# A change to a kernel

A Trainium2 kernel in raw Bass. Each change is traced through the code before it is run; then its result is given, and at the end why.

## The inputs

From the reference program:

~~~python
kernel_name = 'mk_gnn_ffn_d1_gnn_r8_e10ea5'
~~~

The reference program's inputs, by name, type and shape:

~~~text
x: float32 [3750, 256]
src: int32 [120000]
dst: int32 [120000]
edge_type_8: int32 [120000]
L0_gnn_conv_weights: float32 [8, 4, 256, 64]
L0_gnn_attn_l: float32 [8, 4, 64]
L0_gnn_attn_r: float32 [8, 4, 64]
L0_gnn_h_bias: float32 [256]
L0_ffn_Wr: float32 [256, 8]
L0_ffn_br: float32 [8]
L0_ffn_ln_g: float32 [8, 256]
L0_ffn_ln_b: float32 [8, 256]
L0_ffn_W1: float32 [8, 256, 1024]
L0_ffn_b1: float32 [8, 1024]
L0_ffn_W2: float32 [8, 1024, 256]
L0_ffn_b2: float32 [8, 256]
~~~

## The kernel

This version passes the check below. Parts that the changes do not touch are left out, as marked.

~~~python
from contextlib import ExitStack
import numpy as np
import concourse.bass as bass
import concourse.mybir as mybir
F32 = mybir.dt.float32
I32 = mybir.dt.int32
U32 = mybir.dt.uint32
ALU = mybir.AluOpType
ACT = mybir.ActivationFunctionType
AX = mybir.AxisListType
P = 128
N_NODES = 3750
N_EDGES = 120000
D = 256
HEADS = 4
HD = D // HEADS
RELS = 8
EXPERTS = 8
HID = 1024
TILES = -(-N_NODES // P)
ROWS = TILES * P
KD = D // P
KH = HID // P
FW = D + HEADS
UNIT = 128
BLK = 2
EBLOCKS = -(-N_EDGES // (BLK * UNIT))
CHUNK_ROWS = (EBLOCKS + 1) * BLK
PAIRS = EBLOCKS + TILES - 1
GB = 16
GU = GB * BLK
assert GU * HEADS == P
SIZES = [GB] * ((PAIRS - 18) // GB) + [10, 8]
GROUPS = len(SIZES)
BASES = [sum(SIZES[:g]) for g in range(GROUPS)]
assert sum(SIZES) == PAIRS and all(n % 2 == 0 and 0 < n <= GB for n in SIZES)
QUAD = 4
BIG = 1.0e38
EPS = 1e-5
SLOPE = 0.2
LBP = 67
LBJ = EBLOCKS // LBP
assert LBP * LBJ == EBLOCKS
SLOT_TILE = 256
SLOT_TILES = (2 * ROWS + EXPERTS * (SLOT_TILE - 1)) // SLOT_TILE
SLOTS = SLOT_TILES * SLOT_TILE
# ... lines 47 to 52 left out
C_W = C_SLOT + SLOT_TILES
# ... lines 54 to 71 left out
def pair_numbers():
    n = np.full((GROUPS, GB), PAIRS, np.float32)
    for g in range(GROUPS):
        n[g, :SIZES[g]] = BASES[g] + np.arange(SIZES[g])
    return np.broadcast_to(n.reshape(1, GROUPS * GB), (TILES - 1, GROUPS * GB))
class Chain:
    def __init__(self, eng, sem):
        self.eng, self.sem, self.base, self.n = eng, sem, 0, 0
    def start(self, base):
        self.base, self.n = base, 0
    def __call__(self, ins):
        ins.then_inc(self.sem, 1)
        self.n += 1
        self.eng.wait_ge(self.sem, self.base + self.n)
def wait_apart(pool, sem, value, carrier):
    pool.wait_ge(sem, value)
    pool.sem_inc(carrier, 1)
# ... lines 89 to 96 left out
def node_stage(nc, sb, x, conv, conv_t, attn, edges, numbers_dram, feats, slots_x, cst_dram):
    with ExitStack() as ctx:
        def t(name, shape, dt=F32):
            return ctx.enter_context(nc.sbuf_tensor(name, shape, dt))
        def sem(name):
            return ctx.enter_context(nc.semaphore(name))
        W = D + 2 * HEADS
        BUFS = 3
        BATCHES = ((0, 6), (6, 18), (18, TILES))
# ... lines 106 to 128 left out
        psF = ctx.enter_context(nc.psum_tensor("psF", [P, BUFS, 2, 512], F32))
        psT = ctx.enter_context(nc.psum_tensor("psT", [P, 512], F32))
        psW = ctx.enter_context(nc.psum_tensor("psW", [P, 512], F32))
# ... lines 132 to 138 left out
        xh_ready, xT_ready, xT_copied = sem("xh_ready"), sem("xT_ready"), sem("xT_copied")
# ... lines 140 to 143 left out
        xs, er_sb, cst, acc = sb["xs"], sb["er"], sb["cst"], sb["acc"]
# ... lines 145 to 149 left out
        def on_act(n):
            return n < 16 or n % 2 == 0
        def act_done(n):
            return sum(on_act(m) for m in range(n + 1))
        def dve_done(n):
            return n + 1 - act_done(n)
        def evacuate(eng, copy, mine, done, i):
# ... lines 157 to 159 left out
            for n in range(4 * i, 4 * i + 4):
# ... lines 161 to 165 left out
                copy(er_sb[:, i].rearrange("p (h r) -> p r h", r=RELS)[:, 2 * pair:2 * pair + 2],
                     psF[:, n % BUFS, :, FW:W]).then_inc(done, 1)
        with nc.Block() as block:
            @block.sync
            def _(sp):
                sp.dma_start(attn_c[:], attn.rearrange("(k p) a -> p k a", p=P)).then_inc(attn_in, 16)
                sp.dma_start(cst[:], cst_dram).then_inc(cst_in, 16)
                for k in range(KD):
                    sp.dma_start(wt[:, k].rearrange("p r c -> p (r c)"), conv_t[k * P:(k + 1) * P, :]).then_inc(wt_in, 16)
                lo, hi = BATCHES[0]
                sp.dma_start(xs[:, lo:hi], x_tiles[:, lo:hi]).then_inc(x_in[0], 16)
                for k in range(KD):
                    sp.dma_start(wext[:, k, :, 0:D], conv[k * P:(k + 1) * P, :].rearrange("p (r c) -> p r c", r=RELS)).then_inc(w_in, 16)
                for b, (lo, hi) in enumerate(BATCHES[1:], 1):
                    sp.dma_start(xs[:, lo:hi], x_tiles[:, lo:hi]).then_inc(x_in[b], 16)
                with nc.allow_non_contiguous_dma("one word of each edge block"):
                    sp.dma_start(last_i[:], last_of).then_inc(last_in, 16)
                sp.dma_start(numbers[:], numbers_dram).then_inc(last_in, 16)
                for i in range(TILES):
                    sp.wait_ge(copied_act, act_done(4 * i + 3))
                    if dve_done(4 * i + 3):
                        sp.wait_ge(copied_dve, dve_done(4 * i + 3))
                    sp.dma_start(feats_tiles[i * P:(i + 1) * P, :],
                                 frow[:, i % 2].rearrange("p r w -> p (r w)")).then_inc(row_stored[i % 2], 16)
                    if i == 2:
                        sp.wait_ge(acc_zero, 1)
                        sp.dma_start(slots_x.rearrange("(k p) f -> p k f", p=P),
                                     acc[:, 0:1, 0:D].to_broadcast([P, SLOTS // P, D])).then_inc(slots_zero, 16)
                for q in range(2):
                    sp.wait_ge(row_stored[q], 16 * (TILES // 2))
                sp.wait_ge(slots_zero, 16)
            @block.gpsimd
            def _(pool):
                pool.memset(acc[:], 0.0).then_inc(acc_zero, 1)
            @block.vector
            def _(dve):
# ... lines 202 to 210 left out
                def scales(b):
                    lo, hi = BATCHES[b]
                    dve.wait_ge(std_ready, b + 1)
                    step(dve.reciprocal(rstd[:, lo:hi], std[:, lo:hi]))
                def normalise(i):
                    if i >= 2:
                        dve.wait_ge(xT_ready, i - 1)
                    dve.tensor_scalar(xh[:, i % 2], xs[:, i], mean[:, i:i + 1], rstd[:, i:i + 1],
                                      ALU.subtract, ALU.mult).then_inc(xh_ready, 1)
                def count_blocks():
                    dve.wait_ge(last_in, 32)
                    step(dve.tensor_copy(last_f[:], last_i[:].rearrange("p j o -> p (j o)")))
                    step(dve.tensor_tensor(below[:], last_f[:].unsqueeze(2).to_broadcast([LBP, LBJ, steps]),
                                           cst[0:LBP, C_THR:C_THR + steps].unsqueeze(1).to_broadcast([LBP, LBJ, steps]),
                                           ALU.is_lt))
                    dve.tensor_reduce(belows[:], below[:].rearrange("p j d -> p d j"), AX.X, ALU.add).then_inc(counts_ready, 1)
                def pass_pairs():
                    dve.wait_ge(counted, 1)
                    step(dve.tensor_tensor(stair[:], psW[0:steps, 0:1], cst[0:steps, C_NUMBER:C_NUMBER + 1], ALU.add))
                    dve.tensor_scalar(passed[:], numbers[:], stair[:], None, ALU.is_gt).then_inc(passed_ready, 1)
                def place_pairs():
                    dve.wait_ge(placed, 1)
                    flat = sb["pair_tile"][:].rearrange("p g b -> p (g b)")
# ... lines 234 to 273 left out
            def _(act):
                def deviation(b):
                    lo, hi = BATCHES[b]
                    act.wait_ge(var_ready, b + 1)
                    act.activation(std[:, lo:hi], std[:, lo:hi], ACT.Sqrt, bias=eps[:]).then_inc(std_ready, 1)
                deviation(0)
                deviation(1)
                for i in range(TILES):
                    act.wait_ge(xT_ready, i + 1)
                    act.copy(xT[:, i % 2].rearrange("p k c -> p (k c)"), psT[:, 0:D]).then_inc(xT_copied, 1)
                    if i == 1:
                        deviation(2)
                    evacuate(act, act.copy, on_act, copied_act, i)
            @block.tensor
            def _(pe):
                def turn(i):
                    pe.wait_ge(xh_ready, i + 1)
                    if i >= 1:
                        pe.wait_ge(xT_copied, i)
                    for k in range(KD):
                        ins = pe.transpose(psT[:, k * P:(k + 1) * P], xh[:, i % 2, k * P:(k + 1) * P], ident)
                    ins.then_inc(xT_ready, 1)
                pe.wait_ge(attn_ready, 1)
                pe.wait_ge(wt_in, 16 * KD)
                for k in range(KD):
                    for r in range(RELS):
                        at = k * 64 + r * 2 * HEADS
                        for c in range(KD):
                            ins = pe.matmul(psW[:, at:at + 2 * HEADS], wt[:, c, r, k * P:(k + 1) * P],
                                            attn_d[:, c, 2 * r:2 * r + 2].rearrange("p a h -> p (a h)"),
                                            start=c == 0, stop=c == KD - 1)
                ins.then_inc(fold_ready, 1)
                turn(0)
                pe.wait_ge(w_in, 16 * KD)
                pe.wait_ge(w_ready, 1)
                for i in range(TILES):
                    pe.wait_ge(xT_copied, i + 1)
                    for pair in range(4):
                        n = 4 * i + pair
                        if n >= BUFS:
                            if on_act(n - BUFS):
                                pe.wait_ge(copied_act, act_done(n - BUFS))
                            else:
                                pe.wait_ge(copied_dve, dve_done(n - BUFS))
                        for j in range(2):
                            for k in range(KD):
                                ins = pe.matmul(psF[:, n % BUFS, j, 0:W], xT[:, i % 2, k], wext[:, k, 2 * pair + j],
                                                start=k == 0, stop=k == KD - 1)
                        ins.then_inc(pair_ready, 1)
                        if pair == 1 and i + 1 < TILES:
                            turn(i + 1)
                    if i == PLAN0 - 2:
                        pe.wait_ge(counts_ready, 1)
                        pe.matmul(psW[0:steps, 0:2], belows[:], ones[:, 0:2], start=True, stop=True).then_inc(counted, 1)
                    if i == PLAN0:
                        pe.wait_ge(passed_ready, 1)
                        pe.matmul(psW[:, 0:GROUPS * GB], ones[0:steps, :], passed[:], start=True, stop=True).then_inc(placed, 1)
def edge_stage(nc, sb, edges, feats):
    with ExitStack() as ctx:
        def t(name, shape, dt=F32):
            return ctx.enter_context(nc.sbuf_tensor(name, shape, dt))
        def psum(name, shape):
            return ctx.enter_context(nc.psum_tensor(name, shape, F32))
        def sem(name):
            return ctx.enter_context(nc.semaphore(name))
        cst, acc, er_sb, pair_tile, pair_row = sb["cst"], sb["acc"], sb["er"], sb["pair_tile"], sb["pair_row"]
# ... lines 340 to 370 left out
        BANKS = 3
# ... lines 372 to 375 left out
        psP = psum("psP", [P, BANKS, 512])
        S_ET, S_LV, S_YZ, S_PHI, S_DT = 0, 128, 288, 352, 356
        SLOTS_Q = GU // QUAD
        LAG = 3
        PQ = QUAD // BLK
        meta_in = [sem("meta_in0"), sem("meta_in1")]
        gath_in = [sem("gath_in0"), sem("gath_in1")]
# ... lines 383 to 386 left out
        exp_ready, scaled, sum_ready, sum_used = sem("exp_ready"), sem("scaled"), sem("sum_ready"), sem("sum_used")
# ... lines 388 to 390 left out
        edge_rows = edges.rearrange("t h c e -> (t h) (c e)")
        def quads(g):
            if not isinstance(g, int):
                return SLOTS_Q
            return SIZES[g] // PQ if 0 <= g < GROUPS else 0
        def pairs_before(g):
            return BASES[g] if isinstance(g, int) else g * GB
        def quads_before(g):
            return BASES[g] // PQ if isinstance(g, int) else g * SLOTS_Q
        def landed(g, q):
            if isinstance(g, int):
                return 16 * BLK * sum(SIZES[q:g + 1:2])
            return 8 * BLK * GB * g + 16 * BLK * GB - 8 * BLK * GB * q
        def each_period(eng, body, first, last_loop):
            for g in range(first):
                body(g, g % 2)
            loops = (last_loop + 1 - first) // 2
            with eng.Fori(0, loops) as i:
                for k in range(2):
                    body(i * 2 + (first + k), (first + k) % 2)
            for g in range(first + 2 * loops, GROUPS):
                body(g, g % 2)
        def there(g):
            return not isinstance(g, int) or 0 <= g < GROUPS
        LAST_LOOP = GROUPS - 4
        with nc.Block() as block:
            @block.sync
            def _(sp):
                def load_meta(g, q):
                    for b in range(GB):
                        r = sp.value_load(pair_row[0:1, bass.ds(g, 1), b], min_val=0, max_val=(CHUNK_ROWS - BLK) * HEADS)
                        sp.dma_start(meta[b * BLK * HEADS:(b + 1) * BLK * HEADS, q],
                                     edge_rows[bass.ds(r, BLK * HEADS), :]).then_inc(meta_in[q], 16)
                load_meta(0, 0)
                load_meta(1, 1)
                def period(g, q):
                    if there(g + 2):
                        sp.wait_ge(rows_ready, g + 1)
                        load_meta(g + 2, q)
                each_period(sp, period, 1, LAST_LOOP)
            @block.gpsimd
            def _(pool):
                def gather_features(g, q, reuse=True):
                    wait_apart(pool, idx_ready, g + 1, carrier)
                    for j in range(quads(g)):
                        if reuse:
                            wait_apart(pool, sum_ready, pairs_before(g - 2) + PQ * j + PQ, carrier)
                        for u in range(j * QUAD, (j + 1) * QUAD):
                            pool.indirect_dma_start(gath[:, q, u], None, feats,
                                                    bass.IndirectOffsetOnAxis(ap=idxT[:, q, u:u + 1], axis=0)).then_inc(gath_in[q], 16)
                each_period(pool, lambda g, q: gather_features(g, q, not isinstance(g, int) or g >= 2), 2, GROUPS - 3)
            @block.vector
            def _(dve):
                step = Chain(dve, v_step)
                def meta_rows(g, q):
                    dve.wait_ge(meta_in[q], 8 * GB * g + 16 * GB - 8 * GB * q)
                    dst, src, typ = (meta[:, q, k * UNIT:(k + 1) * UNIT] for k in range(3))
                    dve.scalar_tensor_tensor(rows[:, 0], src, float(RELS), typ, ALU.mult, ALU.add)
                    dve.tensor_copy(rows[:, 2], typ)
                    dve.tensor_scalar(rows[:, 1], dst, sb["tile_off"][:, bass.ds(g, 1)], None, ALU.add).then_inc(rows_ready, 1)
                    dve.wait_ge(rows_ready, g + 1)
                    dve.tensor_scalar(cat[:, q, 2:4], rows[:, 1, 0:UNIT:UNIT - 1], 64.0, sb["tile_of"][:, bass.ds(g, 1)],
                                      ALU.mult, ALU.add)
                    dve.tensor_copy(cat[:, q, 4:5], rows[:, 1, 0:1])
                    dve.memset(reset[:, q, 0:UNIT + 1:UNIT], 0.0)
                    step(dve.tensor_tensor(reset[:, q, 1:UNIT], rows[:, 1, 1:UNIT], rows[:, 1, 0:UNIT - 1], ALU.not_equal))
                    dve.tensor_scalar(reset[:, q, 1:UNIT], reset[:, q, 1:UNIT], -BIG, None, ALU.mult)
                def meta_columns(g, q):
                    dve.wait_ge(rowsT_ready, g + 1)
                    step(dve.tensor_tensor(typeT[:, q], psS[:, 2 * P:3 * P:HEADS].unsqueeze(2).to_broadcast([P, GU, RELS]),
                                           iota8.unsqueeze(1).to_broadcast([P, GU, RELS]), ALU.is_equal))
                    dve.tensor_copy(idxT[:, q], psS[:, 0:P:HEADS])
                    dve.tensor_scalar(ndlT[:, q], psS[:, P:2 * P:HEADS], -1.0, None, ALU.mult).then_inc(idx_ready, 1)
                def pick_right(g, q):
                    dve.wait_ge(er_done, quads_before(g) + quads(g))
                    all4 = er_all[:].rearrange("p (u h r) -> p u h r", u=GU, r=RELS)
                    step(dve.tensor_tensor(all4, psE[:].rearrange("p b (u h r) -> p (b u) h r", r=RELS, h=HEADS),
                                           typeT[:, q].unsqueeze(2).to_broadcast([P, GU, HEADS, RELS]), ALU.mult))
                    step(dve.tensor_reduce(er_e[:], all4, AX.X, ALU.add))
                def logits(g, q):
                    dve.wait_ge(gath_in[q], landed(g, q))
                    e0 = e_sb[:, 0].rearrange("p (u h) -> p u h", h=HEADS)
                    step(dve.tensor_tensor(e0, gath[:, q, :, D:FW], er_e[:], ALU.add))
                    dve.scalar_tensor_tensor(e_sb[:, 1], e_sb[:, 0], SLOPE, e_sb[:, 0], ALU.mult, ALU.max).then_inc(e_ready, 1)
                def chunk_maxima(g, q):
                    fwd, bwd = reset[:, q, 0:UNIT], reset[:, q, UNIT:0:-1]
                    dve.wait_ge(eT_ready, g + 1)
                    step(dve.tensor_tensor_scan(seg[:, 0], fwd, psS[:, S_ET:S_ET + UNIT], -BIG, ALU.add, ALU.max))
                    step(dve.tensor_tensor_scan(seg[:, 1, ::-1], bwd, seg[:, 0, ::-1], -BIG, ALU.add, ALU.max))
                    step(dve.tensor_copy(cat[:, q, 0:2], seg[:, 1, 0:UNIT:UNIT - 1]))
                    dve.tensor_tensor(spread[:], cat[:, q].unsqueeze(2).to_broadcast([P, 5, GU]),
                                      masku.unsqueeze(1).to_broadcast([P, 5, GU]), ALU.mult).then_inc(spread_ready, 1)
                def chain_maxima(g, q):
                    lf, ll, kf, kl, fp = (psS[0:HEADS, S_LV + k * GU:S_LV + (k + 1) * GU] for k in range(5))
                    k_last, r_last = lv[:, 0], lv[:, 1]
                    go_on, no_go, single, both, m_first, tail = (lv[:, k] for k in range(2, 8))
                    used = SIZES[g] * BLK if isinstance(g, int) else GU
                    dve.wait_ge(lv_ready, g + 1)
                    step(dve.tensor_copy(k_last[:, 1:GU + 1], kl))
                    dve.tensor_scalar(first_hot[:], iota[0:HEADS, :], fp[:, 0:1], None, ALU.is_equal)
                    step(dve.tensor_tensor(go_on[:, 0:GU], kf, k_last[:, 0:GU], ALU.is_equal))
                    dve.tensor_tensor(single[:, 0:GU], kf, k_last[:, 1:GU + 1], ALU.is_equal)
                    step(dve.tensor_scalar(no_go[:, 0:GU], go_on[:, 0:GU], 1.0, BIG, ALU.subtract, ALU.mult))
                    step(dve.tensor_scalar(single[:, 0:GU], single[:, 0:GU], 1.0, BIG, ALU.subtract, ALU.mult))
                    step(dve.tensor_tensor(both[:, 0:GU], no_go[:, 0:GU], single[:, 0:GU], ALU.min))
                    step(dve.tensor_tensor_scan(r_last[:, 1:GU + 1], both[:, 0:GU], ll, r_last[:, 0:1], ALU.add, ALU.max))
                    step(dve.tensor_tensor(m_first[:, 0:GU], r_last[:, 0:GU], no_go[:, 0:GU], ALU.add))
                    step(dve.tensor_tensor(m_first[:, 0:GU], m_first[:, 0:GU], lf, ALU.max))
                    dve.tensor_copy(tail[:, GU - 1:GU], r_last[:, GU:GU + 1])
                    step(dve.tensor_tensor(tail[:, 0:GU - 1], m_first[:, 1:GU], no_go[:, 1:GU], ALU.add))
                    step(dve.tensor_tensor(tail[:, 0:GU - 1], tail[:, 0:GU - 1], r_last[:, 1:GU], ALU.max))
                    step(dve.tensor_tensor_scan(yz[:, 1, ::-1], both[:, GU:0:-1], tail[:, GU - 1::-1], -BIG, ALU.add, ALU.max))
                    step(dve.tensor_tensor(yz[:, 0], yz[:, 1], single[:, 0:GU], ALU.add))
                    step(dve.tensor_tensor(yz[:, 0], yz[:, 0], m_first[:, 0:GU], ALU.max))
                    step(dve.tensor_tensor(phi_log[:], r_last[:, 0:1], yz[:, 0, 0:1], ALU.subtract))
                    step(dve.tensor_tensor(phi_log[:], phi_log[:], go_on[:, 0:1], ALU.mult))
                    dve.tensor_scalar(phi_diag[:], ident[0:HEADS, 0:HEADS], phi_log[:], None, ALU.mult).then_inc(yz_ready, 1)
                    dve.tensor_copy(k_last[:, 0:1], k_last[:, used:used + 1])
                    step(dve.tensor_copy(r_last[:, 0:1], r_last[:, used:used + 1]))
                def shifts(g, q):
                    fwd, bwd = reset[:, q, 0:UNIT], reset[:, q, UNIT:0:-1]
                    dve.wait_ge(yzT_ready, g + 1)
                    step(dve.tensor_tensor(yz_all[:], psS[:, S_YZ:S_YZ + 2 * GU].rearrange("p (y u) -> p y u", y=2),
                                           masku.unsqueeze(1).to_broadcast([P, 2, GU]), ALU.mult))
                    step(dve.tensor_reduce(yz_col[:], yz_all[:], AX.X, ALU.add))
                    step(dve.tensor_tensor_scan(seg[:, 0], fwd, seg[:, 1], yz_col[:, 0:1], ALU.add, ALU.max))
                    step(dve.tensor_tensor_scan(seg[:, 1, ::-1], bwd, seg[:, 0, ::-1], yz_col[:, 1:2], ALU.add, ALU.max))
                    dve.tensor_tensor(dn[:], psS[:, S_ET:S_ET + UNIT], seg[:, 1], ALU.subtract).then_inc(dn_ready, 1)
                def tile_acc(g, b):
                    d = dve.value_load(pair_tile[0:1, bass.ds(g, 1), b], min_val=0, max_val=TILES - 1)
                    return acc[:, bass.ds(d, 1), :].rearrange("p a w -> p (a w)")
                def scale(g, q, j):
                    if j >= quads(g):
                        return
                    feat = gath[:, q, j * QUAD:(j + 1) * QUAD, 0:D].rearrange("p u (h d) -> p u h d", h=HEADS)
                    alpha = psA[:, j * QUAD * HEADS:(j + 1) * QUAD * HEADS].rearrange("p (u h) -> p u h", h=HEADS)
                    dve.tensor_tensor(feat, feat, alpha.unsqueeze(3).to_broadcast([P, QUAD, HEADS, HD]),
                                      ALU.mult).then_inc(scaled, 1)
                def add(g, j):
                    if j >= quads(g):
                        return
                    for b in range(PQ * j, PQ * j + PQ):
                        into = tile_acc(g, b)
                        dve.wait_ge(sum_ready, pairs_before(g) + b + 1)
                        dve.tensor_tensor(into, into, psP[:, b % BANKS, 0:FW], ALU.add).then_inc(sum_used, 1)
                        dve.wait_ge(sum_used, pairs_before(g) + b + 1)
                def carry_over(g):
                    into = tile_acc(g, 0)
                    dve.tensor_tensor(into[:, D:FW], into[:, D:FW], phi[:], ALU.mult)
                    feat = into[:, 0:D].rearrange("p (h d) -> p h d", h=HEADS)
                    step(dve.tensor_tensor(feat, feat, phi[:].unsqueeze(2).to_broadcast([P, HEADS, HD]), ALU.mult))
                dve.memset(lv[:, 0, 0:1], -1.0)
                step(dve.memset(lv[:, 1, 0:1], -BIG))
                step(dve.memset(lv[:, 5, GU:GU + 1], 0.0))
                meta_rows(0, 0)
                meta_columns(0, 0)
                meta_rows(1, 1)
                meta_columns(1, 1)
                pick_right(0, 0)
                STEPS = 29
                prologue = []
                def period(g, q):
                    if not isinstance(g, int) or g == LAST_LOOP + 1:
                        if not prologue:
                            prologue.append(step.base + step.n)
                        step.start(prologue[0] + (g - 1) * STEPS)
                    before = g - 1
                    logits(g, q)
                    add(before, 2)
                    scale(before, 1 - q, 4)
                    chunk_maxima(g, q)
                    add(before, 3)
                    scale(before, 1 - q, 5)
                    chain_maxima(g, q)
                    add(before, 4)
                    scale(before, 1 - q, 6)
                    scale(before, 1 - q, 7)
                    shifts(g, q)
                    add(before, 5)
                    add(before, 6)
                    dve.wait_ge(exp_ready, g + 1)
                    scale(g, q, 0)
                    if there(g + 2):
                        meta_rows(g + 2, q)
                    add(before, 7)
                    carry_over(g)
                    scale(g, q, 1)
                    if there(g + 2):
                        meta_columns(g + 2, q)
                    add(g, 0)
                    scale(g, q, 2)
                    add(g, 1)
                    scale(g, q, 3)
                    if there(g + 1):
                        pick_right(g + 1, 1 - q)
                    assert isinstance(g, int) or step.n == STEPS, step.n
                each_period(dve, period, 1, LAST_LOOP)
                last, q = GROUPS - 1, (GROUPS - 1) % 2
                for j in range(2, SLOTS_Q):
                    add(last, j)
                    scale(last, q, j + 2)
            @block.scalar
            def _(act):
                def one_hot(g, q, j):
                    if j >= quads(g):
                        return
                    if j == 0:
                        act.wait_ge(idx_ready, g + 1)
                    if not isinstance(g, int) or g >= 2:
                        act.wait_ge(sum_ready, pairs_before(g - 2) + PQ * j + PQ)
                    for k in range(QUAD):
                        u = j * QUAD + k
                        ins = act.activation(square[:, j % 2, k], iota, ACT.Square, bias=ndlT[:, q, u:u + 1])
                    ins.then_inc(squared, 1)
                    act.wait_ge(squared, quads_before(g) + j + 1)
                    act.activation(hot[:, q, j * QUAD:(j + 1) * QUAD], square[:, j % 2], ACT.Relu, bias=1.0,
                                   scale=-1.0).then_inc(hot_ready, 1)
                def copy(g, j):
                    if j >= quads(g):
                        return
                    act.wait_ge(hotT_ready, quads_before(g) + j + 1)
                    act.copy(hotT[:, j % 2], psOT[:]).then_inc(hotT_copied, 1)
                def both(g, q, js):
                    for j in js:
                        one_hot(g, q, j)
                        if j:
                            copy(g, j - 1)
                both(0, 0, range(SLOTS_Q))
                copy(0, SLOTS_Q - 1)
                def period(g, q):
                    both(g + 1, 1 - q, range(5))
                    act.wait_ge(dnT_ready, g + 1)
                    act.activation(phi[:], psS[:, S_PHI:S_PHI + HEADS], ACT.Exp)
                    act.activation(psA[:, 0:P], psS[:, S_DT:S_DT + P], ACT.Exp)
                    act.activation(gath[:, q, :, D:FW], psS[:, S_DT:S_DT + P].rearrange("p (u h) -> p u h", h=HEADS),
                                   ACT.Exp).then_inc(exp_ready, 1)
                    both(g + 1, 1 - q, range(5, SLOTS_Q))
                    copy(g + 1, SLOTS_Q - 1)
                each_period(act, period, 1, LAST_LOOP)
            @block.tensor
            def _(pe):
                def meta_rows(g):
                    pe.wait_ge(rows_ready, g + 1)
                    for k in range(3):
                        ins = pe.transpose(psS[:, k * P:(k + 1) * P], rows[:, k], ident)
                    ins.then_inc(rowsT_ready, 1)
                def turn(g, q, j):
                    if j >= quads(g):
                        return
                    pe.wait_ge(hot_ready, quads_before(g) + j + 1)
                    if j or not isinstance(g, int) or g > 0:
                        pe.wait_ge(hotT_copied, quads_before(g) + j)
                    for k in range(QUAD):
                        ins = pe.transpose(psOT[:, k * P:(k + 1) * P], hot[:, q, j * QUAD + k], ident)
                    ins.then_inc(hotT_ready, 1)
                def right_logits(g, j):
                    if not 0 <= j < quads(g):
                        return
                    W = RELS * HEADS
                    tables = []
                    for b in range(PQ * j, PQ * j + PQ):
                        d = pe.value_load(pair_tile[0:1, bass.ds(g, 1), b], min_val=0, max_val=TILES - 1)
                        tables.append(er_sb[:, bass.ds(d, 1), :].rearrange("p a c -> p (a c)"))
                    pe.wait_ge(hotT_copied, quads_before(g) + j + 1)
                    for k in range(QUAD):
                        u = j * QUAD + k
                        ins = pe.matmul(psE[:, u * W // 512, u * W % 512:u * W % 512 + W], hotT[:, j % 2, k * P:(k + 1) * P],
                                        tables[k // BLK], start=True, stop=True)
                    ins.then_inc(er_done, 1)
                def total(g, q, j):
                    if j >= quads(g):
                        return
                    pe.wait_ge(scaled, quads_before(g) + j + 1)
                    for b in range(PQ * j, PQ * j + PQ):
                        if b >= BANKS:
                            pe.wait_ge(sum_used, pairs_before(g) + b - BANKS + 1)
                        elif not isinstance(g, int) or g > 0:
                            pe.wait_ge(sum_used, pairs_before(g))
                        for u in range(b * BLK, (b + 1) * BLK):
                            ins = pe.matmul(psP[:, b % BANKS, 0:FW], hot[:, q, u], gath[:, q, u],
                                            start=u % BLK == 0, stop=u % BLK == BLK - 1)
                        ins.then_inc(sum_ready, 1)
                meta_rows(0)
                meta_rows(1)
                for j in range(SLOTS_Q):
                    turn(0, 0, j)
                    right_logits(0, j - 1)
                right_logits(0, SLOTS_Q - 1)
                def period(g, q):
                    def slot(s):
                        turn(g + 1, 1 - q, s)
                        if s == 0:
                            pe.wait_ge(e_ready, g + 1)
                            pe.transpose(psS[:, S_ET:S_ET + P], e_sb[:, 1], ident).then_inc(eT_ready, 1)
                        right_logits(g + 1, s - 1)
                        if s == 5 and there(g + 2):
                            meta_rows(g + 2)
                        if s < SLOTS_Q - LAG:
                            total(g - 1, 1 - q, s + LAG)
                        else:
                            total(g, q, s - (SLOTS_Q - LAG))
                    slot(0)
                    slot(1)
                    pe.wait_ge(spread_ready, g + 1)
                    pe.matmul(psS[0:HEADS, S_LV:S_LV + 5 * GU], selh, spread[:].rearrange("p k u -> p (k u)"),
                              start=True, stop=True).then_inc(lv_ready, 1)
                    slot(2)
                    pe.wait_ge(yz_ready, g + 1)
                    pe.matmul(psS[:, S_PHI:S_PHI + HEADS], first_hot[:], phi_diag[:], start=True, stop=True)
                    pe.matmul(psS[:, S_YZ:S_YZ + 2 * GU], selht, yz[:].rearrange("p y u -> p (y u)"),
                              start=True, stop=True).then_inc(yzT_ready, 1)
                    slot(3)
                    pe.wait_ge(dn_ready, g + 1)
                    pe.transpose(psS[:, S_DT:S_DT + P], dn[:], ident).then_inc(dnT_ready, 1)
                    for s in range(4, SLOTS_Q):
                        slot(s)
                    right_logits(g + 1, SLOTS_Q - 1)
# ... lines 708 to 710 left out
def route_stage(nc, sb, bias, wr, br, slots_x):
    with ExitStack() as ctx:
        def t(name, shape, dt=F32):
            return ctx.enter_context(nc.sbuf_tensor(name, shape, dt))
        def sem(name):
            return ctx.enter_context(nc.semaphore(name))
        TE = TILES * EXPERTS
        cst, acc, xs, slot_i, weight = sb["cst"], sb["acc"], sb["xs"], sb["slot_i"], sb["weight"]
        ident = cst[:, C_ID:C_ID + P]
        bias_all = t("bias_all", [P, D])
# ... lines 721 to 751 left out
        psT = ctx.enter_context(nc.psum_tensor("psT_r", [P, 2, 512], F32))
        psL = ctx.enter_context(nc.psum_tensor("psL", [P, 512], F32))
        psC = ctx.enter_context(nc.psum_tensor("psC_r", [P, 2, 512], F32))
# ... lines 755 to 763 left out
        def tile(ap, i):
            return ap[:, bass.ds(i, 1), :].rearrange("p a f -> p (a f)")
        with nc.Block() as block:
            @block.sync
            def _(sp):
                sp.dma_start(bias_all[:], bias.to_broadcast([P, D])).then_inc(small_in, 16)
                sp.dma_start(wr_sb[:], wr.rearrange("(k p) e -> p k e", p=P)).then_inc(small_in, 16)
                sp.dma_start(br_all[:], br.to_broadcast([P, EXPERTS])).then_inc(small_in, 16)
            @block.scalar
            def _(act):
                act.wait_ge(var_ready, 1)
                act.activation(std[:], std[:], ACT.Sqrt, bias=eps[:]).then_inc(std_ready, 1)
                with act.Fori(0, TILES // 2) as i:
                    for q in range(2):
                        act.wait_ge(xtT_ready, i * 2 + q + 1)
                        act.copy(xtT[:, q].rearrange("p k c -> p (k c)"), psT[:, q, 0:D]).then_inc(xtT_copied, 1)
                act.wait_ge(var_ready, 2)
                act.activation(std[:], std[:], ACT.Sqrt, bias=eps[:]).then_inc(std_ready, 1)
                act.wait_ge(shifted, 1)
                act.activation(prob[:], prob[:], ACT.Exp).then_inc(exped, 1)
            @block.tensor
            def _(pe):
                pe.wait_ge(small_in, 48)
                for i in range(TILES):
                    pe.wait_ge(xt_ready, i + 1)
                    if i >= 2:
                        pe.wait_ge(xtT_copied, i - 1)
                    for k in range(KD):
                        ins = pe.transpose(psT[:, i % 2, k * P:(k + 1) * P], xt[:, i, k * P:(k + 1) * P], ident)
                    ins.then_inc(xtT_ready, 1)
                    for j in ([i - 1] if i >= 1 else []) + ([i] if i == TILES - 1 else []):
                        pe.wait_ge(xtT_copied, j + 1)
                        for k in range(KD):
                            ins = pe.matmul(psL[:, j * EXPERTS:(j + 1) * EXPERTS], xtT[:, j % 2, k], wr_sb[:, k],
                                            start=k == 0, stop=k == KD - 1)
                ins.then_inc(logits_ready, 1)
                pe.wait_ge(mask_ready, 1)
                counts = mask[:].rearrange("p e t -> p (e t)")
                pe.matmul(psC[:, 0, 0:TE], cst[:, C_TRI:C_TRI + P], counts, start=True, stop=True)
                pe.matmul(psC[:, 1, 0:TE], ones[:], counts, start=True, stop=True).then_inc(counted, 1)
            @block.vector
            def _(dve):
# ... lines 806 to 880 left out
                step(dve.tensor_copy(sb["expert_of"][:], owner[:]))
                def to_send(at, q):
                    dve.tensor_copy(slot_col[:, q], slot_i[:, :, bass.ds(at, 1)].rearrange("p k a -> p (k a)"))
                    dve.tensor_scalar(xn[:, q], tile(xt, at), mean[:, bass.ds(at, 1)], rstd[:, bass.ds(at, 1)],
                                      ALU.subtract, ALU.mult).then_inc(xn_ready, 1)
# ... lines 886 to 892 left out
            def _(pool):
                with pool.Fori(0, TILES // 2) as i:
                    for q in range(2):
                        wait_apart(pool, xn_ready, i * 2 + q + 1, carrier)
                        for k in range(2):
                            pool.indirect_dma_start(slots_x, bass.IndirectOffsetOnAxis(ap=slot_col[:, q, k:k + 1], axis=0),
                                                    xn[:, q], None).then_inc(scattered[q], 16)
                for q in range(2):
                    pool.wait_ge(scattered[q], 32 * (TILES // 2))
def expert_stage(nc, sb, experts1, experts2, b2, slots_x, slots_y):
    with ExitStack() as ctx:
        def t(name, shape, dt=F32):
            return ctx.enter_context(nc.sbuf_tensor(name, shape, dt))
        def sem(name):
            return ctx.enter_context(nc.semaphore(name))
        HALVES = SLOT_TILE // P
        MG = 512 // SLOT_TILE
        GROUPS_H = KH // MG
        BANKS = 4
        N = SLOT_TILES
# ... lines 913 to 920 left out
        psX = ctx.enter_context(nc.psum_tensor("psX", [P, 2, 512], F32))
        psH = ctx.enter_context(nc.psum_tensor("psH", [P, BANKS, 512], F32))
        psY = ctx.enter_context(nc.psum_tensor("psY", [P, 2, 512], F32))
# ... lines 924 to 927 left out
        xT_ready, xe_ready = sem("xT_ready_e"), sem("xe_ready")
        h_ready, h_used = sem("h_ready"), sem("h_used")
        y_ready, y_copied = sem("y_ready"), sem("y_copied")
        H_CREDIT = BANKS * MG
        Y_CREDIT = 2 * HALVES
        def w1(q, k, m):
            return w1buf[:, q, k * HID + m * P:k * HID + (m + 1) * P]
        def w2(q, m):
            return w2buf[:, q, m * D:(m + 1) * D]
        def bank(q, g):
            return (q * GROUPS_H + g) % BANKS
        def each_tile(eng, body):
            loops = (N - 2) // 2
            with eng.Fori(0, loops) as i:
                body(i * 2, 0, True, True)
                body(i * 2 + 1, 1, True, True)
            for s in range(2 * loops, N):
                body(s, s % 2, s + 1 < N, s + 2 < N)
        with nc.Block() as block:
            @block.sync
            def _(sp):
                def expert(s):
                    return sp.value_load(sb["expert_of"][0:1, bass.ds(s, 1)], min_val=0, max_val=EXPERTS - 1)
                def load_rows(s, q):
                    sp.dma_start(xrow[:, q], slots_x[bass.ds(s * SLOT_TILE, SLOT_TILE), :].rearrange(
                        "(j p) f -> p j f", p=P)).then_inc(x_in[q], 16)
                def load_first(e, q):
                    sp.dma_start(w1buf[:, q], experts1[bass.ds(e * P, P), :]).then_inc(w1_in[q], 16)
                def load_second(e, q):
                    sp.dma_start(w2buf[:, q], experts2[bass.ds(e * P, P), :]).then_inc(w2_in[q], 16)
                    sp.dma_start(b2_all[:, q], b2[bass.ds(e, 1), :].to_broadcast([P, D])).then_inc(w2_in[q], 16)
                load_rows(0, 0)
                e0 = expert(0)
                load_first(e0, 0)
                load_rows(1, 1)
                e1 = expert(1)
                load_first(e1, 1)
                load_second(e0, 0)
                load_second(e1, 1)
                def body(s, q, has_next, has_after):
                    if has_after:
                        sp.wait_ge(xT_ready, s + 1)
                        load_rows(s + 2, q)
                        e = expert(s + 2)
                        sp.wait_ge(h_used, s * KH + KH + H_CREDIT)
                        load_first(e, q)
                    sp.wait_ge(y_copied, s * HALVES + HALVES + Y_CREDIT)
                    if has_after:
                        load_second(e, q)
                    sp.dma_start(slots_y[bass.ds(s * SLOT_TILE, SLOT_TILE), :].rearrange("(j p) f -> p j f", p=P),
                                 yrow[:, q]).then_inc(y_stored[q], 16)
                each_tile(sp, body)
                sp.wait_ge(y_stored[0], 16 + 16 * ((N + 1) // 2))
                sp.wait_ge(y_stored[1], 16 + 16 * (N // 2))
            @block.tensor
            def _(pe):
                def turn(s, q, first=False):
                    pe.wait_ge(x_in[q], (s - q) * 8 + 16)
                    if not first:
                        pe.wait_ge(xe_ready, s - 1)
                    for k in range(KD):
                        for j in range(HALVES):
                            ins = pe.transpose(psX[:, q, k * SLOT_TILE + j * P:k * SLOT_TILE + (j + 1) * P],
                                               xrow[:, q, j, k * P:(k + 1) * P], ident)
                    ins.then_inc(xT_ready, 1)
                def first_layer(s, q):
                    pe.wait_ge(xe_ready, s + 1)
                    pe.wait_ge(w1_in[q], (s - q) * 8 + 16)
                    for m in range(KH):
                        if m % MG == 0:
                            pe.wait_ge(h_used, s * KH + m + MG)
                        for k in range(KD):
                            ins = pe.matmul(psH[:, bank(q, m // MG), (m % MG) * SLOT_TILE:(m % MG + 1) * SLOT_TILE],
                                            w1(q, k, m), xeT[:, q, k], start=k == 0, stop=k == KD - 1)
                        if m % MG == MG - 1:
                            ins.then_inc(h_ready, 1)
                def second_layer(s, q):
                    pe.wait_ge(w2_in[q], (s - q) * 16 + 32)
                    pe.wait_ge(h_used, s * KH + KH + H_CREDIT)
                    for j in range(HALVES):
                        pe.wait_ge(y_copied, (s - 1) * HALVES + j + 1 + Y_CREDIT)
                        for m in range(KH):
                            ins = pe.matmul(psY[:, j, 0:D], hT[:, q, m, j * P:(j + 1) * P], w2(q, m),
                                            start=m == 0, stop=m == KH - 1)
                        ins.then_inc(y_ready, 1)
                turn(0, 0, first=True)
                turn(1, 1, first=True)
                first_layer(0, 0)
                def body(s, q, has_next, has_after):
                    if has_next:
                        first_layer(s + 1, 1 - q)
                    if has_after:
                        turn(s + 2, q)
                    second_layer(s, q)
                each_tile(pe, body)
            @block.scalar
            def _(act):
                act.sem_inc(h_used, H_CREDIT)
                def body(s, q, has_next, has_after):
                    act.wait_ge(y_copied, s * HALVES - HALVES + Y_CREDIT)
                    for m in range(KH):
                        if m % MG == 0:
                            act.wait_ge(h_ready, s * GROUPS_H + m // MG + 1)
                        act.activation(hT[:, q, m], psH[:, bank(q, m // MG), (m % MG) * SLOT_TILE:(m % MG + 1) * SLOT_TILE],
                                       ACT.Gelu, bias=w1buf[:, q, E1_B1 + m:E1_B1 + m + 1]).then_inc(h_used, 1)
                each_tile(act, body)
            @block.vector
            def _(dve):
                dve.sem_inc(y_copied, Y_CREDIT)
                dve.sem_inc(y_stored[0], 16)
                dve.sem_inc(y_stored[1], 16)
                def affine(s, q, first=False):
                    dve.wait_ge(xT_ready, s + 1)
                    dve.wait_ge(w1_in[q], (s - q) * 8 + 16)
                    if not first:
                        dve.wait_ge(h_ready, s * GROUPS_H - GROUPS_H)
                    for k in range(KD):
                        ins = dve.tensor_scalar(xeT[:, q, k], psX[:, q, k * SLOT_TILE:(k + 1) * SLOT_TILE],
                                                w1buf[:, q, E1_G + k:E1_G + k + 1], w1buf[:, q, E1_B + k:E1_B + k + 1],
                                                ALU.mult, ALU.add)
                    ins.then_inc(xe_ready, 1)
                affine(0, 0, first=True)
                affine(1, 1, first=True)
                def body(s, q, has_next, has_after):
                    if has_after:
                        affine(s + 2, q)
                    dve.wait_ge(w2_in[q], (s - q) * 16 + 32)
                    dve.wait_ge(y_stored[q], (s - q) * 8 + 16)
                    for j in range(HALVES):
                        dve.wait_ge(y_ready, s * HALVES + j + 1)
                        dve.tensor_tensor(yrow[:, q, j], psY[:, j, 0:D], b2_all[:, q], ALU.add).then_inc(y_copied, 1)
                each_tile(dve, body)
def combine_stage(nc, sb, slots_y, out):
    with ExitStack() as ctx:
        xs, weight = sb["xs"], sb["weight"]
        slot_col = ctx.enter_context(nc.sbuf_tensor("slot_col_c", [P, 4, 2], I32))
        ys = ctx.enter_context(nc.sbuf_tensor("ys", [P, 4, 2, D], F32))
        copied = ctx.enter_context(nc.semaphore("slots_copied"))
        landed = [ctx.enter_context(nc.semaphore(f"y_landed{q}")) for q in range(4)]
        carrier = ctx.enter_context(nc.semaphore("carrier_c"))
        half = ctx.enter_context(nc.semaphore("half_summed"))
        summed = ctx.enter_context(nc.semaphore("summed"))
        stored = ctx.enter_context(nc.semaphore("out_stored"))
        WHOLE = TILES // 2
        with nc.Block() as block:
            @block.gpsimd
            def _(pool):
                with pool.Fori(0, WHOLE) as i:
                    for q in range(2):
                        at = i * 2 + q
                        pool.wait_ge(summed, at + 1)
                        pool.tensor_copy(slot_col[:, q], sb["slot_i"][:, :, bass.ds(at, 1)].rearrange(
                            "p k a -> p (k a)")).then_inc(copied, 1)
                        wait_apart(pool, copied, at + 1, carrier)
                        for k in range(2):
                            pool.indirect_dma_start(ys[:, q, k], None, slots_y, bass.IndirectOffsetOnAxis(
                                ap=slot_col[:, q, k:k + 1], axis=0)).then_inc(landed[q], 16)
            @block.vector
            def _(dve):
                dve.sem_inc(summed, 2)
                with dve.Fori(0, WHOLE) as i:
                    for q in range(2):
                        at = i * 2 + q
                        row = xs[:, bass.ds(at, 1), :].rearrange("p a f -> p (a f)")
                        dve.wait_ge(landed[q], i * 32 + 32)
                        dve.scalar_tensor_tensor(row, ys[:, q, 0], weight[:, 0, bass.ds(at, 1)], row,
                                                 ALU.mult, ALU.add).then_inc(half, 1)
                        dve.wait_ge(half, at + 1)
                        dve.scalar_tensor_tensor(row, ys[:, q, 1], weight[:, 1, bass.ds(at, 1)], row,
                                                 ALU.mult, ALU.add).then_inc(summed, 1)
            @block.sync
            def _(sp):
                with sp.Fori(0, TILES) as i:
                    sp.wait_ge(summed, i + 3)
                    sp.dma_start(out[bass.ds(i * P, P), :], xs[:, bass.ds(i, 1), :].rearrange("p a f -> p (a f)")).then_inc(stored, 16)
                sp.wait_ge(stored, 16 * TILES)
def build(nc, ins, out):
    feats = nc.dram_tensor("feats", (ROWS * RELS, FW), F32, kind="Internal").ap()
    slots_x = nc.dram_tensor("slots_x", (SLOTS, D), F32, kind="Internal").ap()
    slots_y = nc.dram_tensor("slots_y", (SLOTS, D), F32, kind="Internal").ap()
    with ExitStack() as ctx:
        def keep(name, shape, dt=F32):
            return ctx.enter_context(nc.sbuf_tensor(name, shape, dt))
# ... lines 1111 to 1117 left out
            "pair_tile": keep("pair_tile", [1, GROUPS, GB], I32),
# ... lines 1119 to 1129 left out
def kernel(x, src, dst, edge_type_8, L0_gnn_conv_weights, L0_gnn_attn_l, L0_gnn_attn_r, L0_gnn_h_bias, L0_ffn_Wr,
# ... lines 1131 to 1133 left out
    def padded(a, rows, fill=0):
        a = np.asarray(a)
        return np.concatenate([a, np.full((rows - a.shape[0],) + a.shape[1:], fill, a.dtype)])
    def chunks(a, fill):
        return padded(a, CHUNK_ROWS * UNIT, fill).reshape(CHUNK_ROWS, UNIT)
    def columns(a, chunk):
        return np.asarray(a).reshape(EXPERTS, chunk, P).transpose(0, 2, 1)
# ... lines 1141 to 1161 left out
    ins = {name: nc.dram_tensor(f"in_{name}", a.shape, mybir.dt.from_np(a.dtype), kind="ExternalInput").ap()
           for name, a in arrays.items()}
    out = nc.dram_tensor("out", (ROWS, D), F32, kind="ExternalOutput").ap()
# ... lines 1165 to 1168 left out
~~~

## The check

Each version is built for the chip and then run in the instruction-level simulator with its race detector on. The run must end, and the outputs must be finite and agree with the reference within bounds. A version can fail by a data race, a semaphore race, a deadlock, NaN or inf, wrong values, a read of memory that it has not written, or a refusal by the build. The simulator fills memory that was never written with NaN and refuses most reads of bytes that still belong to an earlier tile. The race detector takes semaphore waits and drains, with what follows from them, as order. Queue order serves between TensorE's matmuls and transposes, except in the row-tile case below; on another engine it does not order a compute instruction's write after an earlier compute instruction's read, whatever the distance. It also counts as data races, when nothing orders them, two engines on one PSUM bank and 32-partition quadrant, reads included; two matmuls from different row tiles of one tiling mode into one bank and quadrant; and two Pool instructions in which different Q7 cores both read or both write the same 16 partitions, the cores being counted from each operand's start partition. A wait on an engine's compute instruction covers its earlier compute instructions. Most reads of SBUF or PSUM bytes last written under another tensor's name are refused, padding included.

## Change 1, to the kernel above

~~~diff
--- before.py
+++ after.py
@@ -678,6 +678,8 @@
                 right_logits(0, SLOTS_Q - 1)
                 def period(g, q):
                     def slot(s):
+                        if 0 < s <= quads(g + 1):
+                            pe.wait_ge(gath_in[1 - q], (landed(g - 1, 1 - q) if there(g - 1) else 0) + 16 * QUAD * s)
                         turn(g + 1, 1 - q, s)
                         if s == 0:
                             pe.wait_ge(e_ready, g + 1)
~~~

### Trace

1. The diff has one hunk, in the TensorE `period` of `edge_stage`, at the top of `slot(s)`. For `0 < s <= quads(g + 1)` it adds `pe.wait_ge(gath_in[1 - q], (landed(g - 1, 1 - q) if there(g - 1) else 0) + 16 * QUAD * s)`. It touches the semaphores `gath_in[0]` and `gath_in[1]` only; no tile, PSUM bank, shape or operand changes.

2. Constants. TILES = 30, EBLOCKS = 469, PAIRS = 498, so SIZES is thirty 16s, then 10 and 8, and GROUPS = 32. SLOTS_Q = 8 and PQ = 2. `quads` gives 8 for a full group, 5 for g = 30, 4 for g = 31 and 0 for g = 32. Each quad issues four gathers of +16, so it adds 64. A full group adds 512.

3. Are the thresholds reachable in number? At g = 0, q = 0, `there(-1)` is false and the base is 0, so slots 1 to 7 wait for `gath_in[1]` at 64, 128, ... 448; group 1 supplies 512. At g = 2, q = 0, the base is landed(1, 1) = 256 + 512 - 256 = 512, and the waits are 576 to 960, while group 3 brings the total to 1024. At g = 29, quads(30) = 5, so slots 1 to 5 add 64 to 320 and group 30 supplies 320. At g = 30, slots 1 to 4 add up to 256, which is group 31's amount. At g = 31 no wait is made. Every count exists.

4. Could the wait close a cycle with the gathers' own waits? Pool gathers quad j of group g + 1 after `sum_ready` reaches pairs_before(g - 1) + 2j + 2, that is after `total(g - 1, ..., j)`. Slot s waits for quad j = s - 1. Totals 0 to 2 of g - 1 ran in slots 5 to 7 of the preceding period, and slot s' < 5 runs total s' + 3. Before slot 1, totals 0 to 3 are issued; before slot 5, all eight. So j = s - 1 is always covered.

5. The gather also needs `idx_ready` at g + 2. That comes from `meta_columns(g + 1)` in VectorE's period g - 1, which needs `rowsT_ready` from TensorE's slot 5 of period g - 1. `add(g - 2, 7)`, ahead of it, needs the total of slot 4 there. Everything is upstream of TensorE's period g. For g = 0 the indices come from the prologue. No deadlock follows.

6. Which increments can meet a partial wait? In the loaded case g = 0, Pool runs `gather_features(1, 1, False)`: with `reuse` false there is one wait on `idx_ready`, then 32 indirect DMAs in succession, all `.then_inc(gath_in[q], 16)`. Nothing waits for quad 0 before quad 1 is issued. TensorE at slot 1 waits for 64 out of a possible 512.

7. Does issue order from one Pool queue rescue it? The Trainium skill's DMA page says that nothing orders DMAs across the 16 engines, and that a semaphore shared by two DMAs in flight can reach a threshold through the later DMA's early completions. So 64 can be made of increments from the first four gathers or of a mixture with the fifth and later ones. The wait can be met by different increments.

8. Does the loop avoid this through its reuse waits? For a middle g, totals 0 to 3 of g - 1 are issued before slot 1's wait, so quads 0 to 3 of g + 1 may all be in flight while TensorE waits for one quad's 64. The ambiguity recurs.

9. Contrast the older reader: `dve.wait_ge(gath_in[q], landed(g, q))` asks for the whole amount outstanding. Group g + 2's gathers, on the same semaphore, are held by `sum_ready` of group g, which follows that wait through `scaled`. There only one set of increments can satisfy it. The new waits are the first on `gath_in` at a count inside a group.

10. Do data hazards arise? TensorE reads `gath` only in `total`, still behind `scaled`, so no tile is read on the strength of the partial count. Values and memory order stay as they were. The line that drives TensorE's periods is left out; the analysis takes 0 to GROUPS - 1, as the other engines have.

11. Weighing: counts and progress hold, operands are legal, and no data depends on the new waits. What remains is the ambiguous wait at slot 1 of period 0, present on every schedule because no wait separates the gathers. A semaphore race is forecast there first; the doubt is whether the detector treats gathers of one Pool queue as completing in order.

Verdict before the run: it fails with a semaphore race (chance of passing: 14 in 100).

### Result

The version failed with a semaphore race.

~~~text
SemaphoreRace: PE (I-7138) waits for semaphore $131 gath_in1 >= 64, which can be met by Pool (I-3279) (incremented it to 16), Pool (I-3282) (incremented it to 32), Pool (I-3285) (incremented it to 48), Pool (I-3288) (incremented it to 64) and also by Pool (I-3330) (incremented it to 288), Pool (I-3333) (incremented it to 304), Pool (I-3336) (incremented it to 320), Pool (I-3339) (incremented it to 336): on hardware the wait may pass after either.
~~~

## Trying a fix

Steps 6, 7 and 11 found it: PE's wait for `gath_in1` >= 64 can be met by group 1's gathers u = 0 to 3 (16 to 64) or u = 17 to 20 (288 to 336). Pool must land each quad before issuing the next, in every group.

~~~diff
--- before.py
+++ after.py
@@ -436,4 +436,6 @@
                         if reuse:
                             wait_apart(pool, sum_ready, pairs_before(g - 2) + PQ * j + PQ, carrier)
+                        if j:
+                            wait_apart(pool, gath_in[q], (landed(g - 2, q) if there(g - 2) else 0) + 16 * QUAD * j, carrier)
                         for u in range(j * QUAD, (j + 1) * QUAD):
                             pool.indirect_dma_start(gath[:, q, u], None, feats,
~~~

Quad j is now issued only after base + 64 * j, so every increment that a TensorE wait leaves uncounted follows those it counts. Across groups `sum_ready` still separates them. Pool waits only for gathers already issued, so no cycle appears. The risks are the additional register expressions in Pool's loop and the higher total on `carrier`. Both look small beside the closed ordering, and a pass is likely. Chance of passing: 85 in 100.

The patched version passed the check.

The pass bears out that ordering the quads closes the race; the patched version was not run on a chip. It cures the fault but over-orders, giving up the overlap of one group's quads. "Pool must land each quad before issuing the next, in every group" is too strong: by the range in step 10, TensorE's added waits start with group 1, so group 0 needs none, and a semaphore per quad would also serve.

## Why change 1 failed

The rule is in the Trainium skill's DMA page: the 16 engines finish independently, so DMAs in flight on one semaphore can fill a partial count between them. Before the change, `logits` took the whole amount, and group g + 2's gathers were held behind it. The mechanism is real on a chip, but by the printed code an early pass would spoil no data: `scale` follows that full wait, and `total` follows `scaled`.

The trace in hindsight. Steps 6 and 7 decided it, and the message bears out the semaphore, the value and the place named in steps 6 and 11. The counts in steps 2 and 3 hold when recounted. The result settles the doubt in step 11: the detector does not take all gathers of one Pool queue as completing in order. Step 10 took the left-out TensorE driver line as 0 to GROUPS - 1. Steps 4 and 5 argued from code that the added TensorE waits do not deadlock; the patched version, which keeps them, ran to its end.

To carry over. When a wait is added on a semaphore that several DMAs in flight increment, check that every increment it does not count is ordered after the wait, or after the increments that it counts. Where neither holds, a count for the first few can be filled by later ones, even from one queue.
